# A change to a kernel

A Trainium2 kernel in raw Bass. Each change is traced through the code before it is run; then its result is given, and at the end why.

## The inputs

From the reference program:

~~~python
kernel_name = 'mk_seq_postln_d1_jaxref_r4_f3a9bd'
_drawn_inputs = setup_inputs
def setup_inputs(seed: int=0):
    np.random.seed(seed)
    _w = jnp.asarray
    def _L0_attn_setup():
        import jax, jax.numpy as jnp
        import numpy as np
        B, L, D = (2, 512, 256)
        H = 16
        DH = D // H
        def rope_tables(seq_len, dim):
            inv_freq = 1.0 / 10000.0 ** (jnp.arange(0, dim, 2, dtype=jnp.float32) / dim)
            t = jnp.arange(seq_len, dtype=jnp.float32)
            freqs = jnp.outer(t, inv_freq)
            emb = jnp.concatenate([freqs, freqs], -1)
            return (jnp.cos(emb), jnp.sin(emb))
        def rotate_half(x):
            x1, x2 = (x[..., :x.shape[-1] // 2], x[..., x.shape[-1] // 2:])
            return jnp.concatenate([-x2, x1], axis=-1)
        key = jax.random.key(seed)
        k1, k2, k3 = jax.random.split(key, 3)
        x = jax.random.normal(k1, (B, L, D), dtype=jnp.float32)
        Wqkv = jax.random.normal(k2, (D, 3 * D), dtype=jnp.float32) / np.sqrt(D)
        Wo = jax.random.normal(k3, (D, D), dtype=jnp.float32) / np.sqrt(D)
        return {'x': x, 'Wqkv': Wqkv, 'Wo': Wo}
    _L0_attn_in = _L0_attn_setup()
    def _L0_ffn_setup():
        import jax, jax.numpy as jnp
        import numpy as np
        D, H, O, E, TOPK = (256, 1024, 256, 8, 2)
        B, S = (4, 256)
        key = jax.random.key(seed)
        ks = jax.random.split(key, 12)
        std = 0.02
        return {'hidden_states': jax.random.normal(ks[0], (B, S, D), dtype=jnp.float32), 'norm_weight': jnp.ones((D,), dtype=jnp.float32), 'router_w': jax.random.normal(ks[1], (E, D), dtype=jnp.float32) * std, 'sw1': jax.random.normal(ks[2], (D, H), dtype=jnp.float32) * (1.0 / np.sqrt(D)), 'sb1': jnp.zeros((H,), dtype=jnp.float32), 'sw2': jax.random.normal(ks[3], (H, O), dtype=jnp.float32) * (1.0 / np.sqrt(H)), 'sb2': jnp.zeros((O,), dtype=jnp.float32), 'ew1': jax.random.normal(ks[4], (E, D, H), dtype=jnp.float32) * (1.0 / np.sqrt(D)), 'eb1': jnp.zeros((E, H), dtype=jnp.float32), 'ew2': jax.random.normal(ks[5], (E, H, O), dtype=jnp.float32) * (1.0 / np.sqrt(H)), 'eb2': jnp.zeros((E, O), dtype=jnp.float32)}
    _L0_ffn_in = _L0_ffn_setup()
    _d = {'L0_attn_x': _L0_attn_in['x'], 'L0_attn_Wqkv': _L0_attn_in['Wqkv'], 'L0_attn_Wo': _L0_attn_in['Wo'], 'L0_ffn_norm_weight': _L0_ffn_in['norm_weight'], 'L0_ffn_router_w': _L0_ffn_in['router_w'], 'L0_ffn_sw1': _L0_ffn_in['sw1'], 'L0_ffn_sb1': _L0_ffn_in['sb1'], 'L0_ffn_sw2': _L0_ffn_in['sw2'], 'L0_ffn_sb2': _L0_ffn_in['sb2'], 'L0_ffn_ew1': _L0_ffn_in['ew1'], 'L0_ffn_eb1': _L0_ffn_in['eb1'], 'L0_ffn_ew2': _L0_ffn_in['ew2'], 'L0_ffn_eb2': _L0_ffn_in['eb2']}
    _x0 = _d['L0_attn_x']
    _d['L0_attn_x'] = jax.random.normal(jax.random.fold_in(jax.random.key(seed), 1), (8, 512, 256), dtype=_x0.dtype)
    del _x0
    return _d
def setup_inputs(seed=0):
    import zlib
    import numpy as np
    out = dict(_drawn_inputs(seed))
    spreads = {'L0_ffn_norm_weight': (1.0, 0.2),
     'L0_ffn_sb1': (0.0, 0.1),
     'L0_ffn_sb2': (0.0, 0.1),
     'L0_ffn_eb1': (0.0, 0.1),
     'L0_ffn_eb2': (0.0, 0.1)}
    factors = {}
    for name, (base, spread) in spreads.items():
        noise = np.random.default_rng([zlib.crc32(name.encode()), seed]).standard_normal(out[name].shape)
        drawn = base * np.exp(spread * noise) if base else spread * noise
        out[name] = jnp.asarray(drawn.astype(out[name].dtype))
    for name, factor in factors.items():
        out[name] = (out[name] * factor).astype(out[name].dtype)
    return out
~~~

## The kernel

This version passes the check below. Parts that the changes do not touch are left out, as marked.

~~~python
from contextlib import ExitStack
import concourse.bass as bass
from concourse import mybir
import numpy as np
F32 = mybir.dt.float32
F32R = mybir.dt.float32r
BF16 = mybir.dt.bfloat16
U32 = mybir.dt.uint32
I32 = mybir.dt.int32
ALU = mybir.AluOpType
ACT = mybir.ActivationFunctionType
AX_X = mybir.AxisListType.X
# ... lines 13 to 28 stand in the diff
    B = T // L
    NT = L // P
    DC = D // P
    G = 4
    HG = H // G
    U = G * NT
    NG = B * HG
# ... lines 36 to 52 left out
    assert NT == HG and NG % BODY == 0 and U == 16
# ... lines 54 to 71 stand in the diff
        prob = a.sb("prob", [P, PR, L], F32)
# ... lines 73 to 90 left out
        s_w = a.sem("w_loaded")
# ... lines 92 to 94 left out
        s_xh, s_xl = a.sem("x_hi"), a.sem("x_lo")
        s_const = a.sem("constants")
# ... lines 97 to 105 left out
        s_onrm = a.sem("o_normed")
# ... lines 107 to 132 left out
        def groups(eng, period, after_loop=None, passes=PASSES):
# ... lines 134 to 146 left out
        def heads_of(t):
# ... lines 148 to 154 stand in the diff
            out_seq = attn_out.rearrange("(b t p) d -> b p t d", t=NT, p=P)
            sp.dma_start(w[:, :, :], Wqkv.rearrange("(c p) n -> p c n", p=P)).then_inc(s_w, 16)
            sp.dma_start(xt[:, 0, :, :], x_seq[0]).then_inc(s_x[0], 16)
            sp.dma_start(cos[:, :, :], rope_cos).then_inc(s_tab, 16)
            sp.dma_start(sin[:, :, :], rope_sin).then_inc(s_tab, 16)
            sp.dma_start(xt[:, 1, :, :], x_seq[1]).then_inc(s_x[1], 16)
# ... lines 161 to 182 left out
            def period(p, it):
# ... lines 184 to 187 left out
                if valid(p + 1, NG):
                    place_max(p + 1, it)
# ... lines 190 to 195 stand in the diff
                        norm.load_attention(sp, attn_out, b)
            sp.wait_ge(s_init, 8)
# ... lines 198 to 203 stand in the diff
                lambda: pool.memset(ident[:, :], 0.0),
                lambda: pool.affine_select(out=ident[:, :], in_=ident[:, :], compare_op=ALU.not_equal, fill=1.0,
                                           base=0, pattern=[[-1, P]], channel_multiplier=1),
                lambda: pool.memset(identf[:, :], 0.0),
                lambda: pool.affine_select(out=identf[:, :], in_=identf[:, :], compare_op=ALU.not_equal, fill=1.0,
                                           base=0, pattern=[[-1, P]], channel_multiplier=1),
                lambda: pool.memset(zero, 0.0),
# ... lines 211 to 216 stand in the diff
            def x_lo(b, it):
                v = b + 1
                pool.wait_ge(s_xh, v if it is None else v + it * 2)
                pool.tensor_tensor(xl[:, b % 2], xt[:, b % 2], xh[:, b % 2].bitcast(F32), ALU.subtract).then_inc(s_xl, 1)
# ... lines 221 to 393 left out
        def _(dve):
# ... lines 395 to 472 left out
            def period(p, it):
                for u in range(U):
# ... lines 475 to 488 left out
                    if u == COPY_MAX and valid(p + 1, NG):
                        copy_max(p + 1, it)
# ... lines 491 to 522 stand in the diff
        mv = a.sb("mv", [P, 4, 2], F32)
        sd = a.sb("sd", [P, 4, 4], F32)
        ms = a.sb("ms", [P, 4, 1], F32)
        sw = [a.sb(f"sw{i}", [P, SWP, 512], F32) for i in range(2)]
        psT = [a.ps(f"psT{i}", [P, 512], F32) for i in range(2)]
# ... lines 528 to 538 stand in the diff
        s_y = a.sem("residual_added")
# ... lines 540 to 545 left out
        s_xw = a.sem("x1_weighted")
# ... lines 547 to 549 left out
# ... lines 550 to 569 stand in the diff
                        sp.dma_start(w[:, :, :].rearrange("p a b -> p (a b)").rearrange("p (c n) -> p c n", n=n),
# ... lines 571 to 592 stand in the diff
                    pool.tensor_tensor(m.sw_lo[q // SWP][:, q % SWP, :], sw[q // SWP][:, q % SWP, :],
                                       m.sw_hi[q // SWP][:, q % SWP, :].bitcast(F32), ALU.subtract).then_inc(s_swl, 1)
            pool.wait_ge(s_xw, TILES)
            pool.wait_ge(s_swl, 2 * SWP)
        SLOTS = TILES + 8
        def stages(slot, lags):
# ... lines 599 to 605 stand in the diff
                    i = turn
                    b, t = i // NT, i % NT
                    if t == 0:
                        pe.wait_ge(given.s_at[b], 16)
# ... lines 610 to 633 left out
                if route is not None:
# ... lines 635 to 638 left out
                    if i >= 2:
                        pe.wait_ge(s_lcp, i - 1)
                    for c in range(DC):
                        ins = pe.matmul(psL[i % 2][:, 0:E], m.rowsT[:, c, i * P:(i + 1) * P], rw[:, c, :],
                                        start=(c == 0), stop=(c == DC - 1))
# ... lines 644 to 650 stand in the diff
# ... lines 651 to 677 left out
                if route is not None:
                    i = route
                    act.wait_ge(s_log, i + 1)
                    act.activation(m.logits[:, i, :], psL[i % 2][:, 0:E], ACT.Copy).then_inc(s_lcp, 1)
        @block.vector
        def _(dve):
            done = [0]
            def link(ins):
# ... lines 686 to 691 stand in the diff
# ... lines 692 to 694 left out
                    dve.tensor_scalar(m.acc[:, i, :], y[:, i % 4, :], mv[:, i % 4, 0:1], sd[:, i % 4, 1:2],
                                      ALU.subtract, ALU.mult).then_inc(s_x1, 1)
# ... lines 697 to 702 left out
                if proj is not None:
                    i = proj
                    b, t = i // NT, i % NT
# ... lines 706 to 715 stand in the diff
        self.parity = k % 2
        self.n = k if it is None else k + it * 2
# ... lines 718 to 731 left out
class Shared:
    def __init__(self, a, m, first, buffers=1):
        self.m, self.first, self.buffers = m, first, buffers
        self.DC, self.D = m.rowsT.shape[1], m.acc.shape[2]
        self.HC = m.sb1.shape[1]
        self.BL = 2 * P
        self.xh = a.sb("xh", [P, 2, self.DC, self.BL], F32R)
        self.xl = a.sb("xl", [P, 2, self.DC, self.BL], F32R)
        self.h32 = a.sb("h32", [P, 4, self.BL], F32)
        self.hh = [a.sb(f"hh{i}", [P, self.HC, self.BL], F32R) for i in range(buffers)]
        self.hl = [a.sb(f"hl{i}", [P, self.HC, self.BL], F32R) for i in range(buffers)]
        self.psU = [a.ps(f"psU{i}", [P, 512], F32) for i in range(4)]
        self.psD = [a.ps(f"psD{i}", [P, 2, self.D], F32) for i in range(2)]
        self.rows_hi_ready, self.rows_lo_ready = a.sem("rows_hi"), a.sem("rows_lo")
        self.up_done = a.sem("up")
        self.relu_done = a.sem("relu")
        self.hi_ready, self.lo_ready = a.sem("hidden_hi"), a.sem("hidden_lo")
        self.down_done = a.sem("down")
        self.added = a.sem("added")
# ... lines 751 to 755 left out
    def rows_hi(self, act, n):
        n.wait(act, self.up_done, self.HC, -self.HC)
        act.activation(self.xh[:, n.parity], self.rows_of(n), ACT.Copy).then_inc(self.rows_hi_ready, 1)
    def rows_lo(self, dve, n):
        n.wait(dve, self.rows_hi_ready, 1, 1)
        dve.tensor_tensor(self.xl[:, n.parity], self.rows_of(n), self.xh[:, n.parity].bitcast(F32),
                          ALU.subtract).then_inc(self.rows_lo_ready, 1)
# ... lines 763 to 790 left out
    def down(self, pe, n, part=0, parts=1):
# ... lines 792 to 796 left out
        for step in range(part * steps, (part + 1) * steps):
# ... lines 798 to 800 left out
            ps, rows = self.psD[n.parity][:, r, :], slice(r * P, (r + 1) * P)
# ... lines 802 to 806 left out
    def add(self, dve, n):
# ... lines 808 to 814 stand in the diff
    POOLED = 2
    LOOPED = (NB - 1) // 2 * 2
    BIASED = TILES // 4
    LT = m.list_tile
# ... lines 819 to 829 stand in the diff
# ... lines 830 to 838 left out
        base = a.sb("base", [P, E], F32)
        pos = a.sb("pos", [P, TILES, E], F32)
        spot = a.sb("spot", [P, 2, TILES], F32)
        past = a.sb("past", [P, NL, E], F32)
        tef = a.sb("tef", [P, NL], F32)
# ... lines 844 to 851 stand in the diff
# ... lines 852 to 855 left out
        s_sc = [a.sem(f"rows_scattered{i}") for i in range(2)]
        s_dve = a.sem("vector_chain")
        rev = mk[:, 0:E]
# ... lines 859 to 871 stand in the diff
# ... lines 872 to 879 left out
        def _(pe):
            def do(n):
                shared.up(pe, n)
                if n.is_number(RANK_AFTER):
                    pe.wait_ge(s_both, 1)
                    pe.wait_ge(s_k, 32)
                    flat = both[:, :, :].rearrange("p t e -> p (t e)")
# ... lines 887 to 892 stand in the diff
            def do(n):
                for h in range(shared.HC):
# ... lines 895 to 900 stand in the diff
        @block.vector
        def _(dve):
# ... lines 903 to 958 left out
            def do(n):
# ... lines 960 to 969 left out
# ... lines 970 to 975 stand in the diff
            shared.rows_lo(dve, Nth(2))
            shared.add(dve, Nth(0))
# ... lines 978 to 984 left out
# ... lines 985 to 990 stand in the diff
            D = m.acc.shape[2]
            pool.memset(rows[:, :, D:], 0.0).then_inc(s_put, 1)
            pool.wait_ge(s_home, 16)
            pool.wait_ge(s_put, 1)
            per_sem = TILES // 2 * 16
            for k in range(2):
# ... lines 997 to 999 left out
                else:
                    for j in range(2):
                        pool.wait_ge(s_sc[j], per_sem)
                    pool.tensor_copy(rows[:, :, D], home[:, k, :]).then_inc(s_put, 1)
                pool.wait_ge(s_put, k + 2)
                for i in range(TILES):
                    landed = k * per_sem + 16 * (i // 2)
                    if landed:
# ... lines 1008 to 1018 stand in the diff
        self.w2 = [a.sb("w2_0", [P, HID // P, D], F32)]
        self.b1 = a.sb("b1", [P, 2, HID // P], F32)
        self.b2 = a.sb("b2", [P, 2, D], F32)
        self.s_w1 = [a.sem(f"w1_loaded{i}") for i in range(2)]
        self.s_w2 = [a.sem(f"w2_loaded{i}") for i in range(2)]
# ... lines 1024 to 1029 stand in the diff
    def load_w1(self, sp, k, e):
        src = self.sources[0]
        sp.dma_start(self.w1[k][:, :, :], src[bass.ds(e, 1)].rearrange("o (c p) h -> p (o c) h", p=P)).then_inc(self.s_w1[k], 16)
    def load_b1(self, sp, k, e):
        sp.dma_start(self.b1[:, k, :], self.sources[1][bass.ds(e, 1)].rearrange("o p h -> p (o h)")).then_inc(self.s_b1[k], 16)
    def load_w2(self, sp, k, e):
        src = self.sources[2]
# ... lines 1037 to 1047 stand in the diff
    DC, HC = D // P, HID // P
    LT = m.list_tile
    NL = m.tile_expert.shape[1]
    RT = LT // P
# ... lines 1052 to 1077 stand in the diff
        s_w1h, s_w1l = a.sem("w1_hi"), a.sem("w1_lo")
# ... lines 1079 to 1083 left out
        s_y = a.sem("outputs")
        s_st = [a.sem(f"stored{i}") for i in range(2)]
# ... lines 1086 to 1090 left out
        class Tile:
            def __init__(self, n, it=None, step=2):
                self.n, self.it, self.step = n, it, step
                self.k = n % 2
                self.j = n if it is None else n + it * step
            def plus(self, d):
                return Tile(self.n + d, self.it, self.step)
            def exists(self):
                return self.it is not None or 0 <= self.n < NL
            def wait(self, eng, s, per_tile, off):
                v = per_tile * self.n + off
                if self.it is None:
                    if v > 0:
                        eng.wait_ge(s, v)
                else:
                    assert v > 0
                    eng.wait_ge(s, v + self.it * (self.step * per_tile))
            def wait_pair(self, eng, s, per_use, uses):
                v = per_use * (self.n // 2 + uses)
                if self.it is None:
                    if v > 0:
                        eng.wait_ge(s[self.k], v)
# ... lines 1113 to 1122 stand in the diff
                late, out = t.plus(-1), t.plus(-3)
                if out.exists() and not (out.it is None and out.n == 0):
                    out.wait(sp, s_y, 1, -1)
                    weights.load_b2(sp, out.k, expert_of(out))
                if t.exists():
                    t.wait(sp, s_xl, 1, -1)
                    sp.dma_start(xs[:, t.k], x_tile[bass.ds(t.j, 1)].rearrange("o p r d -> p (o r) d")).then_inc(s_x[t.k], 16)
                    if not (t.it is None and t.n == 0):
                        t.wait(sp, s_w1l, WP, -WP)
                        weights.load_w1(sp, t.k, expert_of(t))
                if late.exists() and not (late.it is None and late.n == 0):
                    e = expert_of(late)
                    late.wait(sp, s_rel, HC, -HC)
                    weights.load_b1(sp, late.k, e)
                    late.wait(sp, s_w2l, WP, -WP)
                    weights.load_w2(sp, late.k, e)
# ... lines 1139 to 1146 left out
        def periods(eng, period, step=2):
# ... lines 1148 to 1150 left out
            with eng.Fori(0, passes) as it:
                for n in range(FIRST, FIRST + step):
                    period(Tile(n, it, step))
            for n in range(FIRST + passes * step, NL):
# ... lines 1155 to 1164 stand in the diff
                                   ALU.subtract).then_inc(s_w2l, 1)
            def scatter(t):
                for r in range(RT):
                    pool.indirect_dma_start(rows_y, bass.IndirectOffsetOnAxis(ap=home[:, t.n % 4, r:r + 1], axis=0),
                                            ys[:, t.k, r, :], None).then_inc(s_st[t.k], 16)
# ... lines 1170 to 1178 left out
            periods(pool, period, 4)
# ... lines 1180 to 1190 stand in the diff
                for c in range(DC):
                    for r in range(RT):
                        ins = pe.transpose(psT[:, c, r * P:(r + 1) * P], xs[:, t.k, r, c * P:(c + 1) * P], ident[:, :])
                ins.then_inc(s_tr, 1)
            def down(t, h):
# ... lines 1196 to 1200 left out
                for r in range(RT):
                    ps, rows = psD[t.k][:, r, :], slice(r * P, (r + 1) * P)
# ... lines 1203 to 1232 left out
        def _(act):
            def rows_hi(t):
                t.wait(act, s_tr, 1, 1)
                t.wait(act, s_up, HC, -HC)
                act.activation(xh[:, t.k], psT[:, :, :], ACT.Copy).then_inc(s_xh, 1)
# ... lines 1238 to 1254 left out
            def period(t):
                up, ahead = t.plus(1), t.plus(2)
                for q in range(WP):
# ... lines 1258 to 1261 left out
                    if ahead.exists():
# ... lines 1263 to 1271 stand in the diff
            def rows_lo(t):
                t.wait(dve, s_xh, 1, 1)
                t.wait_pair(dve, s_st, 16 * RT, -1)
                dve.tensor_tensor(home[:, t.n % 4, :], xs[:, t.k, :, D], spare[:, t.k, :], ALU.max)
                dve.tensor_tensor(xl[:, t.k], psT[:, :, :], xh[:, t.k].bitcast(F32), ALU.subtract).then_inc(s_xl, 1)
# ... lines 1277 to 1293 left out
            def period(t):
                was, up, ahead = t.plus(-1), t.plus(1), t.plus(2)
                for q in range(WP):
# ... lines 1297 to 1304 left out
                    if q == 1 and ahead.exists():
# ... lines 1306 to 1318 stand in the diff
    QUADS = TILES // QT
# ... lines 1320 to 1326 stand in the diff
        st = a.sb("st", [P, R, 6], F32)
# ... lines 1328 to 1336 stand in the diff
        s_nm = a.sem("mean_scaled")
        s_o = a.sem("normed")
# ... lines 1339 to 1351 stand in the diff
                    shared.hidden_lo(pool, Nth(n), h)
                    shared.hidden_lo(pool, Nth(n), h + 1)
        @block.vector
        def _(dve):
            done = [0]
            def link(ins):
# ... lines 1358 to 1364 stand in the diff
                    i, r = slot, slot % R
# ... lines 1366 to 1376 left out
                if slot >= 2:
# ... lines 1378 to 1381 left out
                    dve.scalar_tensor_tensor(sd[:, r, 2:3], mv[:, r, 0:1], -1.0, sd[:, r, 1:2], ALU.mult, ALU.mult).then_inc(s_nm, 1)
# ... lines 1383 to 1385 left out
                if h == 0 and 2 <= n <= NB + 1:
# ... lines 1387 to 1392 stand in the diff
                        shared.up(pe, Nth(n), 2 * part, 2 * part + 2)
                    if n >= 1:
# ... lines 1395 to 1402 stand in the diff
                    shared.relu(act, Nth(n), h)
# ... lines 1404 to 1410 left out
                if slot >= 3:
# ... lines 1412 to 1414 left out
                    if j >= R:
                        act.wait_ge(s_st[r], 16 * (j // R))
                    act.activation(o[:, r, :], y[:, r, :], ACT.Identity, bias=sd[:, r, 2:3], scale=sd[:, r, 1:2]).then_inc(s_o, 1)
# ... lines 1418 to 1423 stand in the diff
                for k in range(2):
                    sp.dma_start(g[:, q % RQ, k], y_quad[k, q]).then_inc(s_g[q % RQ], 16)
            for q in range(RQ):
                load(q)
            for i in range(TILES):
# ... lines 1429 to 1432 left out
                sp.dma_start(out[i * P:(i + 1) * P, :], o[:, i % R, :]).then_inc(s_st[i % R], 16)
# ... lines 1434 to 1441 stand in the diff
        self.early_blocks = EARLY_BLOCKS
        self.acc = acc
        self.rowsT = a.sb("rowsT", [P, D // P, T], F32)
        self.sw_hi = [a.sb(f"sw{i + 1}_hi", [P, D // P * HID // 512, 512], F32R) for i in range(2)]
        self.sw_lo = [a.sb(f"sw{i + 1}_lo", [P, D // P * HID // 512, 512], F32R) for i in range(2)]
        for i, cols in enumerate((HID, D)):
            for part, t in (("hi", self.sw_hi[i]), ("lo", self.sw_lo[i])):
                v = t[:, :, :].rearrange("p a b -> p (a b)").rearrange("p (c n) -> p c n", n=cols)
                if i == 0 and part == "hi":
                    self.sw1_hi = v
                elif i == 0:
                    self.sw1_lo = v
                elif part == "hi":
                    self.sw2_hi = v
                else:
                    self.sw2_lo = v
        self.sb1 = a.sb("sb1", [P, HID // P], F32)
        self.sb2 = a.sb("sb2", [P, D], F32)
        self.logits = a.sb("logits", [P, n, E], F32)
        self.gate = a.sb("gate", [P, 2, n], F32)
        self.slot = a.sb("slot", [P, 2, n], U32)
        self.tile_expert = a.sb("tile_expert", [P, lists], I32)
def layer(nc, x, xT, Wqkv, rope_cos, rope_sin, Wo, norm_w, router_wT, sw1, sb1c, sw2, sb2,
          ew1, eb1c, ew2, eb2, tri, marks, homes, out):
    T, D = x.shape
    E = ew1.shape[0]
    LT = 256
    slots = (2 * T + E * (LT - 1)) // LT * LT
    attn = nc.dram_tensor("attn_rows", (T, D), F32, kind="Internal").ap()
# ... lines 1471 to 1485 stand in the diff
    from concourse.bass_utils import run_bass_kernel_spmd
    x = np.asarray(L0_attn_x)
    B, L, D = x.shape
    T = B * L
    x2 = np.ascontiguousarray(x.reshape(T, D))
    E, _, HID = L0_ffn_ew1.shape
    DH, LT = 16, 256
# ... lines 1493 to 1498 left out
    tri = np.triu(np.ones((P, P), np.float32), 1)
    lists = (2 * T + E * (LT - 1)) // LT
    marks = np.concatenate([
        np.arange(E, 0, -1), LT * np.arange(T // LT), np.arange(lists), np.arange(T // P) > 0,
    ]).astype(np.float32)
    marks = np.ascontiguousarray(np.broadcast_to(marks, (P, marks.size)))
    homes = np.ascontiguousarray(np.arange(SPARE + 2 * T, dtype=np.float32).reshape(-1, P).T)
# ... lines 1506 to 1509 left out
        "rope_cos": by_tile(np.cos(angles)),
        "rope_sin": by_tile(np.sin(angles) * signs),
# ... lines 1512 to 1532 left out
~~~

## The check

Each version is built for the chip and then run in the instruction-level simulator with its race detector on. The run must end, and the outputs must be finite and agree with the reference within bounds. A version can fail by a data race, a semaphore race, a deadlock, NaN or inf, wrong values, a read of memory that it has not written, or a refusal by the build. The simulator fills memory that was never written with NaN and refuses most reads of bytes that still belong to an earlier tile.

## Change 1, to the kernel above

~~~diff
--- before.py
+++ after.py
@@ -13,16 +13,24 @@
 P = 128
 HOME = 4
 SPARE = 4 * P
+class Program:
+    def __init__(self, nc, ctx):
+        self.nc, self.ctx = nc, ctx
+        self.block = ctx.enter_context(nc.Block())
+        self.ended = []
+    def after_last(self, eng):
+        for s, v in self.ended:
+            eng.wait_ge(s, v)
 class Steps:
-    def __init__(self, nc, ctx, tag):
-        self.nc, self.ctx, self.tag = nc, ctx, tag
+    def __init__(self, pr, ctx, tag):
+        self.pr, self.ctx, self.tag = pr, ctx, tag
     def sb(self, name, shape, dt):
-        return self.ctx.enter_context(self.nc.sbuf_tensor(f"{self.tag}_{name}", shape, dt))
+        return self.ctx.enter_context(self.pr.nc.sbuf_tensor(f"{self.tag}_{name}", shape, dt))
     def ps(self, name, shape, dt):
-        return self.ctx.enter_context(self.nc.psum_tensor(f"{self.tag}_{name}", shape, dt))
+        return self.ctx.enter_context(self.pr.nc.psum_tensor(f"{self.tag}_{name}", shape, dt))
     def sem(self, name):
-        return self.ctx.enter_context(self.nc.semaphore(f"{self.tag}_{name}"))
-def attention(nc, xT, Wqkv, rope_cos, rope_sin, attn_out, slots_x, norm):
+        return self.pr.ctx.enter_context(self.pr.nc.semaphore(f"{self.tag}_{name}"))
+def attention(pr, x, xT, Wqkv, rope_cos, rope_sin, Wo, norm_w, router_wT, attn_out, slots_x, norm):
     D, T = xT.shape
     DH, L = rope_cos.shape[2], P * rope_cos.shape[1]
     H = D // DH
@@ -54,18 +62,18 @@
     Q_PIECES, K_PIECES = (1, 1, 1, 2, 2, 3), (1, 2, 3, 1, 2, 1)
     assert len(Q_PIECES) == len(K_PIECES) == TERMS
     with ExitStack() as ctx:
-        a = Steps(nc, ctx, "att")
+        a = Steps(pr, ctx, "att")
         w = a.sb("w", [P, DC, 3 * D], F32)
         cos = a.sb("cos", [P, NT, DH], F32)
         sin = a.sb("sin", [P, NT, DH], F32)
-        xt = a.sb("xt", [P, 2, DC, L], F32)
+        xt = norm.spare[:, :].rearrange("p (k c l) -> p k c l", k=2, c=DC)
         wh = a.sb("wh", [P, DC, 3 * D], F32R)
         wl = a.sb("wl", [P, DC, 3 * D], F32R)
         xh = a.sb("xh", [P, 2, DC, L], F32R)
         xl = a.sb("xl", [P, 2, DC, L], F32R)
         zero = norm.acc[:, 0:8, :].rearrange("p t d -> p (t d)")
         ident = a.sb("ident", [P, P], BF16)
-        identf = a.sb("identf", [P, P], F32)
+        identf = norm.ident
         stack = a.sb("stack", [P, 2, NT, 2, H, KR], BF16)
         qk = a.sb("qk", [P, RING, 2, G, L], BF16)
         V = a.sb("V", [P, 2, NT, H, 32], F32)
@@ -148,7 +156,7 @@
             return t[:, :].rearrange("p (h d) -> p h d", d=DH)
         def terms(stack, b, t):
             return stack[:, b % 2, t].rearrange("p i h (m d) -> p (i h) m d", d=DH)
-        block = ctx.enter_context(nc.Block())
+        block = pr.block
         @block.sync
         def _(sp):
             x_seq = xT.rearrange("(c p) (b l) -> b p c l", p=P, l=L)
@@ -190,6 +198,8 @@
                 if p == NG - NT + 1:
                     sp.wait_ge(s_zero, zeroed)
                     sp.wait_ge(s_const, 2)
+                    sp.wait_ge(s_xl, B)
+                    norm.load_constants(sp, x, Wo, norm_w, router_wT)
                     for b in range(B - 1):
                         if b >= B - 3:
                             sp.wait_ge(s_ost[b % 2], 16 * (b // 2 + 1))
@@ -198,6 +208,7 @@
             groups(sp, period, passes=PASSES - 1)
             for k in range(2):
                 sp.wait_ge(s_ost[k], 16 * (B // 2))
+            norm.load_attention(sp, attn_out, B - 1)
         @block.gpsimd
         def _(pool):
             for k, step in enumerate((
@@ -211,6 +222,8 @@
                 lambda: pool.memset(V[:, :, :, :, DH + 1:], 0.0),
                 lambda: pool.memset(V[:, :, :, :, DH:DH + 1], 1.0),
                 lambda: pool.memset(qk[96:128, :, 0, :, :], 0.0),
+                lambda: pool.memset(norm.eps[:, 0:1], 1e-5),
+                lambda: pool.memset(norm.eps[:, 1:2], 1e-8),
             )):
                 step().then_inc(s_init, 1)
                 pool.wait_ge(s_init, k + 1)
@@ -491,32 +504,47 @@
             def after_loop():
                 done[0] += LINKS * BODY * (PASSES - 1)
             groups(dve, period, after_loop)
+        pr.ended = [(s_onrm, NG)]
 EARLY_BLOCKS = 11
 class NormInputs:
-    def __init__(self, nc, ctx, T, L, D):
-        a = Steps(nc, ctx, "pre")
+    def __init__(self, pr, ctx, T, L, D, E):
+        a = Steps(pr, ctx, "pre")
+        self.NT, DC = L // P, D // P
         self.acc = a.sb("acc", [P, T // P, D], F32)
+        self.ident = a.sb("ident", [P, P], F32)
+        self.eps = a.sb("eps", [P, 2], F32)
+        self.spare = a.sb("spare", [P, 2 * DC * L], F32)
         self.s_at = [a.sem(f"attention_loaded{b}") for b in range(T // L)]
-        self.NT = L // P
+        self.s_wo, self.s_w = a.sem("projection_weights"), a.sem("norm_weights")
+        self.s_xr = [a.sem(f"residual_loaded{i}") for i in range(2)]
+        def part(start, n):
+            return self.spare[:, start:start + n]
+        self.wo = part(0, DC * D).rearrange("p (c n) -> p c n", c=DC)
+        self.first_x = part(DC * D, self.NT * D).rearrange("p (t d) -> p t d", t=self.NT)
+        self.nw = part(DC * D + self.NT * D, D)
+        self.rw = part(DC * D + self.NT * D + D, DC * E).rearrange("p (c e) -> p c e", c=DC)
+    def load_constants(self, sp, x, Wo, norm_w, router_wT):
+        x_blk = x.rearrange("(b t p) d -> b p t d", t=self.NT, p=P)
+        sp.dma_start(self.wo, Wo.rearrange("(c p) n -> p c n", p=P)).then_inc(self.s_wo, 16)
+        sp.dma_start(self.first_x, x_blk[0]).then_inc(self.s_xr[0], 16)
+        sp.dma_start(self.rw, router_wT.rearrange("(c p) e -> p c e", p=P)).then_inc(self.s_w, 16)
+        sp.dma_start(self.nw, norm_w.partition_broadcast(P)).then_inc(self.s_w, 16)
     def load_attention(self, sp, attn, b):
         src = attn.rearrange("(b t p) d -> b p t d", t=self.NT, p=P)
         sp.dma_start(self.acc[:, b * self.NT:(b + 1) * self.NT, :], src[b]).then_inc(self.s_at[b], 16)
-def norm_and_route(nc, x, attn, Wo, norm_w, router_wT, sw1, sb1c, sw2, sb2, rows, given, m):
+def norm_and_route(pr, x, attn, sw1, sb1c, sw2, sb2, tri, marks, homes, lists, given, m):
     T, D = attn.shape
     DC, NT = D // P, given.NT
-    E = router_wT.shape[1]
+    E = m.logits.shape[2]
+    rows = lists.rows
     NB = T // (NT * P)
     TILES = NB * NT
     SWP = DC * sw1.shape[1] // 512
     SPLIT_FROM = 6
     with ExitStack() as ctx:
-        a = Steps(nc, ctx, "nrm")
-        ident = a.sb("ident", [P, P], F32)
-        eps = a.sb("eps", [P, 2], F32)
-        wo = a.sb("wo", [P, DC, D], F32)
-        rw = a.sb("rw", [P, DC, E], F32)
-        nw = a.sb("nw", [P, D], F32)
-        xr = a.sb("xr", [P, 2, NT, D], F32)
+        a = Steps(pr, ctx, "nrm")
+        ident, eps, wo, rw, nw = given.ident, given.eps, given.wo, given.rw, given.nw
+        xr = [given.first_x, a.sb("xr", [P, NT, D], F32)]
         aT = a.sb("aT", [P, 2, D], F32)
         y = a.sb("y", [P, 4, D], F32)
         st = a.sb("st", [P, 4, 6], F32)
@@ -528,11 +556,9 @@
         psP = [a.ps(f"psP{i}", [P, 512], F32) for i in range(2)]
         psN = [a.ps(f"psN{i}", [P, 512], F32) for i in range(2)]
         psL = [a.ps(f"psL{i}", [P, 512], F32) for i in range(2)]
-        s_wo, s_w = a.sem("projection_weights"), a.sem("weights")
+        s_wo, s_w, s_xr = given.s_wo, given.s_w, given.s_xr
         s_sw = a.sem("shared_weights")
         s_swh, s_swl = a.sem("shared_hi"), a.sem("shared_lo")
-        s_xr = [a.sem(f"residual_loaded{i}") for i in range(2)]
-        s_id = a.sem("identity")
         s_ttr = a.sem("attn_turned")
         s_tcp = a.sem("attn_copied")
         s_prj = a.sem("projected")
@@ -550,20 +576,16 @@
         s_log = a.sem("logits")
         s_lcp = a.sem("logits_copied")
         s_dve = a.sem("vector_chain")
-        block = ctx.enter_context(nc.Block())
+        block = pr.block
         @block.sync
         def _(sp):
             x_blk = x.rearrange("(b t p) d -> b p t d", t=NT, p=P)
-            sp.dma_start(wo[:, :, :], Wo.rearrange("(c p) n -> p c n", p=P)).then_inc(s_wo, 16)
-            sp.dma_start(xr[:, 0], x_blk[0]).then_inc(s_xr[0], 16)
-            sp.dma_start(rw[:, :, :], router_wT.rearrange("(c p) e -> p c e", p=P)).then_inc(s_w, 16)
-            sp.dma_start(nw[:, :], norm_w.partition_broadcast(P)).then_inc(s_w, 16)
-            given.load_attention(sp, attn, NB - 1)
+            pr.after_last(sp)
             for b in range(NB):
                 if b >= 2:
                     sp.wait_ge(s_y, NT * (b - 1))
                 if b >= 1:
-                    sp.dma_start(xr[:, b % 2], x_blk[b]).then_inc(s_xr[b % 2], 16)
+                    sp.dma_start(xr[b % 2][:, :, :], x_blk[b]).then_inc(s_xr[b % 2], 16)
                 if b == 1:
                     for w, src in ((sw[0], sw1), (sw[1], sw2)):
                         n = src.shape[1]
@@ -571,22 +593,16 @@
                                      src.rearrange("(c p) n -> p c n", p=P)).then_inc(s_sw, 16)
                     sp.dma_start(m.sb1[:, :], sb1c).then_inc(s_sw, 16)
                     sp.dma_start(m.sb2[:, :], sb2.partition_broadcast(P)).then_inc(s_sw, 16)
+                if b == 2:
+                    lists.load(sp, tri, marks, homes)
         @block.gpsimd
         def _(pool):
-            for k, step in enumerate((
-                lambda: pool.memset(ident[:, :], 0.0),
-                lambda: pool.affine_select(out=ident[:, :], in_=ident[:, :], compare_op=ALU.not_equal, fill=1.0,
-                                           base=0, pattern=[[-1, P]], channel_multiplier=1),
-                lambda: pool.memset(eps[:, 0:1], 1e-5),
-                lambda: pool.memset(eps[:, 1:2], 1e-8),
-            )):
-                step().then_inc(s_id, 1)
-                pool.wait_ge(s_id, k + 1)
+            pr.after_last(pool)
             pool.wait_ge(s_w, 32)
             pool.wait_ge(s_sw, 64)
             for i in range(TILES):
                 pool.wait_ge(s_x1, i + 1)
-                pool.tensor_tensor(rows[:, i, 0:D], m.acc[:, i, :], nw[:, :], ALU.mult).then_inc(s_xw, 1)
+                pool.tensor_tensor(rows[:, i, 0:D], m.acc[:, i, :], nw, ALU.mult).then_inc(s_xw, 1)
                 if SPLIT_FROM - 5 <= i < SPLIT_FROM - 5 + 4 * SWP and (i - SPLIT_FROM + 5) % 2 == 0:
                     q = (i - SPLIT_FROM + 5) // 2
                     pool.wait_ge(s_swh, q + 1)
@@ -599,7 +615,7 @@
             return [slot - lag if 0 <= slot - lag < TILES else None for lag in lags]
         @block.tensor
         def _(pe):
-            pe.wait_ge(s_id, 2)
+            pr.after_last(pe)
             for slot in range(SLOTS):
                 turn, proj, norm, route = stages(slot, (0, 1, 6, 7))
                 if turn is not None:
@@ -644,7 +660,7 @@
                     ins.then_inc(s_log, 1)
         @block.scalar
         def _(act):
-            act.wait_ge(s_id, 4)
+            pr.after_last(act)
             for slot in range(SLOTS):
                 turn, dev, rms, scale, norm, route = stages(slot, (0, 2, 3, 5, 6, 7))
                 if turn is not None:
@@ -686,6 +702,7 @@
                 ins.then_inc(s_dve, 1)
                 done[0] += 1
                 dve.wait_ge(s_dve, done[0])
+            pr.after_last(dve)
             for slot in range(SLOTS):
                 proj, dev, rms = stages(slot, (1, 3, 4))
                 if dev is not None:
@@ -706,10 +723,24 @@
                     if t == 0:
                         dve.wait_ge(s_xr[b % 2], 16 * (b // 2 + 1))
                     dve.wait_ge(s_prj, i + 1)
-                    dve.tensor_tensor(y[:, i % 4, :], psP[i % 2][:, 0:D], xr[:, b % 2, t, :], ALU.add).then_inc(s_y, 1)
+                    dve.tensor_tensor(y[:, i % 4, :], psP[i % 2][:, 0:D], xr[b % 2][:, t, :], ALU.add).then_inc(s_y, 1)
                     dve.wait_ge(s_y, i + 1)
                     link(dve.bn_stats(st[:, i % 4, :], y[:, i % 4, :]))
                     dve.bn_aggr(mv[:, i % 4, :], st[:, i % 4, :]).then_inc(s_var, 1)
+        pr.ended = [(s_lcp, TILES), (s_swl, 2 * SWP)]
+class DispatchInputs:
+    def __init__(self, pr, ctx, marks, T, D):
+        a = Steps(pr, ctx, "sent")
+        self.trs = a.sb("trs", [P, P], F32)
+        self.mk = a.sb("mk", [P, marks.shape[1]], F32)
+        self.home = a.sb("home", [P, 2, T // P], F32)
+        self.rows = a.sb("rows", [P, T // P, D + HOME], F32)
+        self.s_k = a.sem("constants")
+        self.s_home = a.sem("homes_loaded")
+    def load(self, sp, tri, marks, homes):
+        sp.dma_start(self.mk[:, :], marks).then_inc(self.s_k, 16)
+        sp.dma_start(self.home[:, :, :], homes[:, SPARE // P:].rearrange("p (k t) -> p k t", k=2)).then_inc(self.s_home, 16)
+        sp.dma_start(self.trs[:, :], tri).then_inc(self.s_k, 16)
 class Nth:
     def __init__(self, k, it=None, base=0):
         self.k, self.it, self.base = k, it, base
@@ -808,7 +839,7 @@
         n.wait(dve, self.down_done, 1, 1)
         acc = self.m.acc[:, bass.ds(n.n * 2 + self.first, 2), :]
         dve.tensor_tensor(acc, self.psD[n.parity][:, :, :], acc, ALU.add).then_inc(self.added, 1)
-def shared_and_dispatch(nc, tri, marks, homes, slots_x, rows, weights, m):
+def shared_and_dispatch(pr, homes, slots_x, lists, weights, m):
     TILES, E = m.logits.shape[1], m.logits.shape[2]
     NB = m.early_blocks
     RANK_AFTER = 1
@@ -819,11 +850,9 @@
     NL = m.tile_expert.shape[1]
     MOST = TILES * P // LT
     with ExitStack() as ctx:
-        a = Steps(nc, ctx, "shr")
-        trs = a.sb("trs", [P, P], F32)
+        a = Steps(pr, ctx, "shr")
+        trs, mk, home, rows = lists.trs, lists.mk, lists.home, lists.rows
         ones = a.sb("ones", [P, P], F32)
-        mk = a.sb("mk", [P, marks.shape[1]], F32)
-        home = a.sb("home", [P, 2, TILES], F32)
         prb = a.sb("prb", [P, TILES, E], F32)
         key = a.sb("key", [P, TILES, E], F32)
         oh = a.sb("oh", [P, 2, TILES, E], F32)
@@ -844,8 +873,7 @@
         shared = Shared(a, m, 0)
         psR = a.ps("psR", [P, 512], F32)
         psC = a.ps("psC", [P, 512], F32)
-        s_k = a.sem("constants")
-        s_home = a.sem("homes_loaded")
+        s_k, s_home = lists.s_k, lists.s_home
         s_put = a.sem("homes_put")
         s_sig = a.sem("probabilities")
         s_both = a.sem("experts_marked")
@@ -859,13 +887,12 @@
         thr = mk[:, E:E + MOST]
         idx = mk[:, E + MOST:E + MOST + NL]
         first = mk[:, E + MOST + NL:E + MOST + NL + TILES]
-        assert marks.shape[1] == E + MOST + NL + TILES
-        block = ctx.enter_context(nc.Block())
+        assert mk.shape[1] == E + MOST + NL + TILES
+        block = pr.block
         @block.sync
         def _(sp):
-            sp.dma_start(mk[:, :], marks).then_inc(s_k, 16)
-            sp.dma_start(home[:, :, :], homes[:, SPARE // P:].rearrange("p (k t) -> p k t", k=2)).then_inc(s_home, 16)
-            sp.dma_start(trs[:, :], tri).then_inc(s_k, 16)
+            pr.after_last(sp)
+            weights.load_spare(sp, homes)
             sp.wait_ge(s_tile, 1)
             weights.load_first(sp, m)
         def run(eng, blocks):
@@ -887,6 +914,7 @@
                     pe.matmul(psR[:, 0:TILES * E], trs[:, :], flat, start=True, stop=True)
                     pe.matmul(psC[:, 0:TILES * E], ones[:, :], flat, start=True, stop=True).then_inc(s_rank, 1)
                 shared.down(pe, n)
+            pr.after_last(pe)
             run(pe, do)
         @block.scalar
         def _(act):
@@ -895,6 +923,7 @@
                     shared.relu(act, n, h, rounded=h % 2 == 0 or n.is_number(0) or n.is_number(1))
                 if not n.is_number(NB - 1):
                     shared.rows_hi(act, n.next())
+            pr.after_last(act)
             shared.rows_hi(act, Nth(0))
             act.activation(prb[:, :, :], m.logits[:, :, :], ACT.Sigmoid).then_inc(s_sig, 1)
             run(act, do)
@@ -970,6 +999,7 @@
                 shared.add(dve, n.before())
                 if biased:
                     add_bias(n, 1)
+            pr.after_last(dve)
             shared.rows_lo(dve, Nth(0))
             choose()
             shared.rows_lo(dve, Nth(1))
@@ -985,6 +1015,7 @@
             shared.add(dve, Nth(NB - 1))
         @block.gpsimd
         def _(pool):
+            pr.after_last(pool)
             for n in range(POOLED):
                 for h in range(shared.HC):
                     shared.hidden_lo(pool, Nth(n), h)
@@ -1008,11 +1039,11 @@
                         pool.wait_ge(s_sc[i % 2], landed)
                     pool.indirect_dma_start(slots_x, bass.IndirectOffsetOnAxis(ap=m.slot[:, k, i:i + 1], axis=0),
                                             rows[:, i, :], None).then_inc(s_sc[i % 2], 16)
-            for k in range(2):
-                pool.wait_ge(s_sc[k], 2 * per_sem)
+        pr.ended = [(shared.added, NB)]
+        return [(s, TILES * 16) for s in s_sc]
 class ExpertWeights:
-    def __init__(self, nc, ctx, ew1, eb1c, ew2, eb2):
-        a = Steps(nc, ctx, "ew")
+    def __init__(self, pr, ctx, ew1, eb1c, ew2, eb2, list_tile):
+        a = Steps(pr, ctx, "ew")
         E, D, HID = ew1.shape
         self.last = E - 1
         self.w1 = [a.sb("w1_0", [P, D // P, HID], F32)]
@@ -1024,6 +1055,8 @@
         self.s_b1 = [a.sem(f"b1_loaded{i}") for i in range(2)]
         self.s_b2 = [a.sem(f"b2_loaded{i}") for i in range(2)]
         self.sources = ew1, eb1c, ew2, eb2
+        self.spare = a.sb("spare", [P, 2, list_tile // P], F32)
+        self.s_spare = a.sem("spare_loaded")
     def add_second(self, a):
         for w in (self.w1, self.w2):
             w.append(a.sb(f"w{len(w)}_{w[0].shape[1]}", [P, w[0].shape[1], w[0].shape[2]], F32))
@@ -1037,11 +1070,14 @@
         sp.dma_start(self.w2[k][:, :, :], src[bass.ds(e, 1)].rearrange("o (c p) d -> p (o c) d", p=P)).then_inc(self.s_w2[k], 16)
     def load_b2(self, sp, k, e):
         sp.dma_start(self.b2[:, k, :], self.sources[3][bass.ds(e, 1), :].to_broadcast([P, self.b2.shape[2]])).then_inc(self.s_b2[k], 16)
+    def load_spare(self, sp, homes):
+        k, r = self.spare.shape[1:]
+        sp.dma_start(self.spare[:, :, :], homes[:, 0:k * r].rearrange("p (k r) -> p k r", k=k)).then_inc(self.s_spare, 16)
     def load_first(self, sp, m):
         e = sp.value_load(m.tile_expert[0:1, 0:1], min_val=0, max_val=self.last)
         for load in (self.load_w1, self.load_b1, self.load_w2, self.load_b2):
             load(sp, 0, e)
-def experts(nc, slots_x, weights, homes, rows_y, m):
+def experts(pr, slots_x, weights, sent, ident, rows_y, m):
     w1, w2, b1, b2 = weights.w1, weights.w2, weights.b1, weights.b2
     s_w1, s_w2, s_b1, s_b2 = weights.s_w1, weights.s_w2, weights.s_b1, weights.s_b2
     D, HID = rows_y.shape[1], w1[0].shape[2]
@@ -1052,26 +1088,23 @@
     WP = HC // 2
     assert NL % 2 == 1 and RT * D == 512 and DC * LT == 512
     with ExitStack() as ctx:
-        a = Steps(nc, ctx, "exp")
+        a = Steps(pr, ctx, "exp")
+        home = a.sb("home", [P, 4, RT], U32)
+        ys = a.sb("ys", [P, 2, RT, D], F32)
         weights.add_second(a)
-        ident = a.sb("ident", [P, P], F32)
-        w1h = a.sb("w1h", [P, DC, HID], F32R)
-        w1l = a.sb("w1l", [P, DC, HID], F32R)
         w2h = a.sb("w2h", [P, HC, D], F32R)
         w2l = a.sb("w2l", [P, HC, D], F32R)
         xs = a.sb("xs", [P, 2, RT, slots_x.shape[1]], F32)
-        home = a.sb("home", [P, 4, RT], U32)
-        spare = a.sb("spare", [P, 2, RT], F32)
+        w1h = a.sb("w1h", [P, DC, HID], F32R)
+        w1l = a.sb("w1l", [P, DC, HID], F32R)
+        spare, s_spare = weights.spare, weights.s_spare
         xh = a.sb("xh", [P, 2, DC, LT], F32R)
         xl = a.sb("xl", [P, 2, DC, LT], F32R)
         hh = a.sb("hh", [P, HC, LT], F32R)
         hl = a.sb("hl", [P, HC, LT], F32R)
-        ys = a.sb("ys", [P, 2, RT, D], F32)
         psT = a.ps("psT", [P, DC, LT], F32)
         psU = [a.ps(f"psU{i}", [P, 2, LT], F32) for i in range(WP)]
         psD = [a.ps(f"psD{i}", [P, RT, D], F32) for i in range(2)]
-        s_id = a.sem("identity")
-        s_spare = a.sem("spare_loaded")
         s_x = [a.sem(f"rows_loaded{i}") for i in range(2)]
         s_tr = a.sem("rows_turned")
         s_xh, s_xl = a.sem("rows_hi"), a.sem("rows_lo")
@@ -1113,10 +1146,12 @@
                 else:
                     assert v > 0
                     eng.wait_ge(s[self.k], v + self.it * (self.step // 2 * per_use))
-        block = ctx.enter_context(nc.Block())
+        block = pr.block
         @block.sync
         def _(sp):
-            sp.dma_start(spare[:, :, :], homes[:, 0:2 * RT].rearrange("p (k r) -> p k r", k=2)).then_inc(s_spare, 16)
+            pr.after_last(sp)
+            for landed in sent:
+                sp.wait_ge(*landed)
             def expert_of(t):
                 return sp.value_load(m.tile_expert[0:1, bass.ds(t.j, 1)], min_val=0, max_val=weights.last)
             def step(t):
@@ -1155,10 +1190,7 @@
                 period(Tile(n))
         @block.gpsimd
         def _(pool):
-            pool.memset(ident[:, :], 0.0).then_inc(s_id, 1)
-            pool.wait_ge(s_id, 1)
-            pool.affine_select(out=ident[:, :], in_=ident[:, :], compare_op=ALU.not_equal, fill=1.0,
-                               base=0, pattern=[[-1, P]], channel_multiplier=1).then_inc(s_id, 1)
+            pr.after_last(pool)
             def w2_lo(t, q):
                 t.wait(pool, s_w2h, WP, q + 1)
                 pool.tensor_tensor(w2_piece(w2l, q), w2_piece(w2[t.k], q), w2_piece(w2h, q).bitcast(F32),
@@ -1180,11 +1212,9 @@
             last = Tile(NL - 1)
             last.wait(pool, s_y, 1, 1)
             scatter(last)
-            for k in range(2):
-                pool.wait_ge(s_st[k], 16 * RT * ((NL + 1 - k) // 2))
         @block.tensor
         def _(pe):
-            pe.wait_ge(s_id, 2)
+            pr.after_last(pe)
             def turn(t):
                 t.wait_pair(pe, s_x, 16, 1)
                 t.wait(pe, s_xl, 1, 0)
@@ -1263,9 +1293,10 @@
                         w1_hi(ahead, q)
                     if up.exists():
                         w2_hi(up, q)
-            rows_hi(Tile(0))
+            pr.after_last(act)
             for q in range(WP):
                 w1_hi(Tile(0), q)
+            rows_hi(Tile(0))
             periods(act, period)
         @block.vector
         def _(dve):
@@ -1306,13 +1337,16 @@
                         rows_lo(ahead)
                 if ahead.exists():
                     w1_lo(ahead, WP - 1)
+            pr.after_last(dve)
             dve.wait_ge(s_spare, 16)
-            rows_lo(Tile(0))
             for q in range(WP):
                 w1_lo(Tile(0), q)
+            rows_lo(Tile(0))
             periods(dve, period, 4)
             output(Tile(NL - 1))
-def combine(nc, rows_y, out, m):
+        pr.ended = [(s_y, NL)]
+        m.landed = [(s_st[k], 16 * RT * ((NL + 1 - k) // 2)) for k in range(2)]
+def combine(pr, rows_y, eps, out, m):
     T, D = out.shape
     TILES = T // P
     R, QT, RQ = 8, 2, 6
@@ -1320,7 +1354,7 @@
     NB = TILES // 2 - m.early_blocks
     AHEAD = 2
     with ExitStack() as ctx:
-        a = Steps(nc, ctx, "out")
+        a = Steps(pr, ctx, "out")
         g = a.sb("g", [P, RQ, 2, QT, D], F32)
         y = a.sb("y", [P, R, D], F32)
         o = a.sb("o", [P, R, D], F32)
@@ -1328,9 +1362,7 @@
         mv = a.sb("mv", [P, R, 2], F32)
         sd = a.sb("sd", [P, R, 3], F32)
         shared = Shared(a, m, 2 * m.early_blocks, buffers=2)
-        eps = a.sb("eps", [P, 1], F32)
         s_g = [a.sem(f"outputs_loaded{i}") for i in range(RQ)]
-        s_eps = a.sem("eps_set")
         s_y1 = a.sem("second_added")
         s_var = a.sem("variance")
         s_sd = a.sem("deviation")
@@ -1339,13 +1371,14 @@
         s_y = a.sem("summed")
         s_st = [a.sem(f"stored{i}") for i in range(R)]
         s_dve = a.sem("vector_chain")
-        block = ctx.enter_context(nc.Block())
+        block = pr.block
         def wait_outputs(eng, i):
             q = i // QT
             if i % QT == 0:
                 eng.wait_ge(s_g[q % RQ], 32 * (q // RQ + 1))
         @block.gpsimd
         def _(pool):
+            pr.after_last(pool)
             for slot in range(TILES + 2):
                 n, h = divmod(2 * (slot - 1), shared.HC)
                 if 0 <= n < NB:
@@ -1358,7 +1391,7 @@
                 ins.then_inc(s_dve, 1)
                 done[0] += 1
                 dve.wait_ge(s_dve, done[0])
-            dve.memset(eps[:, :], 1e-5).then_inc(s_eps, 1)
+            pr.after_last(dve)
             shared.rows_lo(dve, Nth(0))
             for slot in range(TILES + 2):
                 if slot < TILES:
@@ -1387,6 +1420,7 @@
                     shared.add(dve, Nth(n - 2))
         @block.tensor
         def _(pe):
+            pr.after_last(pe)
             for n in range(NB + 1):
                 for part in range(4):
                     if n < NB:
@@ -1395,8 +1429,8 @@
                         shared.down(pe, Nth(n - 1), part, 4)
         @block.scalar
         def _(act):
+            pr.after_last(act)
             shared.rows_hi(act, Nth(0))
-            act.wait_ge(s_eps, 1)
             for slot in range(TILES + 3):
                 n, h = divmod(2 * slot, shared.HC)
                 if n < NB:
@@ -1418,6 +1452,9 @@
         @block.sync
         def _(sp):
             y_quad = rows_y[SPARE:].rearrange("(k q t p) d -> k q p t d", k=2, t=QT, p=P)
+            pr.after_last(sp)
+            for landed in m.landed:
+                sp.wait_ge(*landed)
             def load(q):
                 if q >= RQ:
                     sp.wait_ge(s_y, QT * (q - RQ + 1))
@@ -1434,8 +1471,8 @@
             for r in range(R):
                 sp.wait_ge(s_st[r], 16 * (TILES // R))
 class Carried:
-    def __init__(self, nc, ctx, acc, T, D, E, HID, list_tile):
-        a = Steps(nc, ctx, "all")
+    def __init__(self, pr, ctx, acc, T, D, E, HID, list_tile):
+        a = Steps(pr, ctx, "all")
         n = T // P
         self.list_tile = list_tile
         lists = (2 * T + E * (list_tile - 1)) // list_tile
@@ -1471,15 +1508,18 @@
     slots_x = nc.dram_tensor("slots_x", (slots, D + HOME), F32, kind="Internal").ap()
     rows_y = nc.dram_tensor("rows_y", (SPARE + 2 * T, D), F32, kind="Internal").ap()
     with ExitStack() as ctx:
-        given = NormInputs(nc, ctx, T, P * rope_cos.shape[1], D)
-        attention(nc, xT, Wqkv, rope_cos, rope_sin, attn, slots_x, given)
-        m = Carried(nc, ctx, given.acc, T, D, E, sw1.shape[1], LT)
-        weights = ExpertWeights(nc, ctx, ew1, eb1c, ew2, eb2)
-        with nc.sbuf_tensor("all_rows", [P, T // P, D + HOME], F32) as rows:
-            norm_and_route(nc, x, attn, Wo, norm_w, router_wT, sw1, sb1c, sw2, sb2, rows, given, m)
-            shared_and_dispatch(nc, tri, marks, homes, slots_x, rows, weights, m)
-        experts(nc, slots_x, weights, homes, rows_y, m)
-        combine(nc, rows_y, out, m)
+        pr = Program(nc, ctx)
+        given = NormInputs(pr, ctx, T, P * rope_cos.shape[1], D, E)
+        attention(pr, x, xT, Wqkv, rope_cos, rope_sin, Wo, norm_w, router_wT, attn, slots_x, given)
+        m = Carried(pr, ctx, given.acc, T, D, E, sw1.shape[1], LT)
+        with ExitStack() as until_used:
+            weights = ExpertWeights(pr, until_used, ew1, eb1c, ew2, eb2, LT)
+            with ExitStack() as until_sent:
+                lists = DispatchInputs(pr, until_sent, marks, T, D)
+                norm_and_route(pr, x, attn, sw1, sb1c, sw2, sb2, tri, marks, homes, lists, given, m)
+                sent = shared_and_dispatch(pr, homes, slots_x, lists, weights, m)
+            experts(pr, slots_x, weights, sent, given.ident, rows_y, m)
+        combine(pr, rows_y, given.eps, out, m)
 def kernel(L0_attn_x, L0_attn_Wqkv, L0_attn_Wo, L0_ffn_norm_weight, L0_ffn_router_w, L0_ffn_sw1, L0_ffn_sb1,
            L0_ffn_sw2, L0_ffn_sb2, L0_ffn_ew1, L0_ffn_eb1, L0_ffn_ew2, L0_ffn_eb2):
     import concourse.bacc as bacc
~~~

### Trace

1. Hunks in order.
- `Program` holds one block for all phases. `after_last` waits on `pr.ended`. Semaphores move to `pr.ctx`, while SBUF and PSUM stay with each phase.
- Attention: `xt` becomes a view of `norm.spare`, `identf` becomes `norm.ident`, and two eps memsets join the `s_init` chain. `load_constants` is issued at `p == NG - NT + 1`, and block B-1 is loaded at the end.
- Norm: `ident`, `eps`, `wo`, `rw`, `nw` and the first `xr` come from `given`; `s_id` goes.
- `DispatchInputs` holds `trs`, `mk`, `home`, `rows`; the first three are loaded at b == 2.
- Dispatch: pool's closing `s_sc` waits become `sent`.
- Experts: `spare` moves to `weights`, tiles are reordered, and `w1_hi`/`w1_lo` come before `rows_hi`/`rows_lo`.
- Combine: shared `eps`; `m.landed` on sync; weights are freed before it.

2. Constants inside `spare`. It has 2·2·512 = 2048 floats. `wo` takes 0..511, `first_x` 512..1535, `nw` 1536..1791, `rw` 1792..1807. No overlap, in bounds. Could the loads overwrite a live `xt`? B = 8 and NG = 32, so they are issued at p = 29 after `sp.wait_ge(s_xl, B)`. The printed `x_lo` reads `xt` and `xh` and increments once per batch, so 8 means both the rounding and the subtraction of batch 7 are done. That batch is consumed by groups 28..31, so its projection does not need sync's later steps of p = 29. Closed for the printed readers.

3. Identity and eps. The printed steps are `ident` (2), `identf` (2), `zero`, `V` (2), `qk`: eight, matching `sp.wait_ge(s_init, 8)`. The eps steps are 9 and 10, so older thresholds keep their meaning. Who orders eps before norm's Sqrt? Pool waits `s_init` to 10 before its `x_lo`, whose results feed the groups of every batch after the first, counted in `s_onrm`. Closed by `pool.wait_ge(s_init, k + 1)`. Combine's eps operand line is left out; column 0 holds the same 1e-5.

4. Attention to norm. `s_onrm` at 32 covers the compute engines, but the last output store is then still in flight, and only sync waits `s_ost` for it. Which norm writes do not pass through sync? PE's first turn needs `s_at[0]`, loaded earlier, so `aT`, `y` and the small statistics can be written at once. `rows` cannot: pool waits `s_sw` 64, issued by sync after `s_ost`. `sw`, `xr` and the lists are DMA by sync too. `rowsT` starts where attention's `w`, `wh`, `wl` lie.
The norm tiles begin 68288 + 18528 + 34432 = 121248 bytes past the constants; `aT` is at about 125344 and `y` ends near 131488. Attention there has 34.75 KiB up to `ident`, then `stack` (48 KiB if KR = 96), `qk` at 8 KiB per ring slot, and 16 KiB of `V`. With a ring of 4, `V` ends near 131 KiB, above `y`. The staging declaration and RING are left out, so its address cannot be fixed; this stays a possible race, not a shown one.

5. Norm to dispatch. `ended` is `s_lcp` 32 and `s_swl` 8. The last logits copy follows PE's route, which follows the norm stage and the `y` statistics. Pool's splits run for i = 1, 3, .., 15, q = 0..7, eight increments. `psL` is last read by the copy itself. `sw` is last read by pool's subtraction. Closed.

6. Dispatch to experts. `added` reaching NB follows all up, relu, hidden and down work; DVE's choosing is before it in a chain of links. The scatter DMAs still read `rows`. Each semaphore gets 16 tiles × 16 × 2 = 512 = `TILES * 16`; sync waits both before loading any `xs`.
Do other engines write over `rows` first? From the end of `weights`, `rows` spans 1152..34432. Experts place `home` at 0, `ys` 32..4128, the second `w1` 4128..12320, second `w2` ..20512, `w2h` ..28704, `w2l` ..36896, `xs` ..41056, then `w1h`, `w1l`.
The early `w1_hi(Tile(0))` and `w1_lo` land above 41056, off `rows`. Act then meets `t.wait(act, s_tr, 1, 1)`, which needs `s_x`, which needs `sent`; only afterwards can it write `w2h`. DVE's `home` write waits `s_xh` 1. Pool's `w2l` waits `s_w2h`. `ys` and the second weights come later or from sync. The reordering closes this one.

7. Deadlock in the new start? `w1_hi` waits the load sync issued during dispatch; `w1_lo` waits `w1_hi`; PE's turn of tile 0 has `s_xl` threshold 0; `rows_hi` has threshold -8 on `s_up`. Neither engine waits for something placed behind it. `spare` is loaded in dispatch and DVE still waits `s_spare` 16.

8. Experts to combine. `s_y` 39 is the last output; the scatters of `ys` may be in flight, with `home` as indices. Combine starts at the old weights: `g` is 6·2·2·256·4 = 24576 bytes, while `home` and `ys` lie at 18528..22656, wholly under `g`. `g` is written only by sync, after `m.landed`: tiles 20 and 19, 640 and 608 increments. `y`, `o` and the rest lie above 24576, over consumed weights. `rows_y` is read after the same waits. Closed.

9. Space in experts, in bytes. Constants: 32768 + 512 + 32 + 8192 = 41504 (eps padded). Carried: 32768 + 32768 + 32 + 1024 + 1024 + 256 + 256 + 160 = 68288. Weights: 8192 + 8192 + 64 + 2048 + 32 = 18528. Experts: 82016 (41056 up to `xs`, then 16384 + 8192 + 16384). Sum 210336. The Trainium skill's SBUF page gives 224 − 16, about 208 KiB usable; about 2,500 remain. Dispatch grows by under 9 KiB: 162752 + 28672 for `Shared` leaves about 21,400 for small tiles, which is roomy for those printed; the rest are left out. Combine is about 196 KB.

10. Semaphores now live to the end. A rough guess over all tags is near 170; the Trainium skill's overview gives the 256 on the core, of which some are reserved. Not a full count, but likely with room.

11. Operands. `nw` is a [P, 256] view; `xr[b % 2][:, t, :]` works for both the view and the tensor; `first_x` is reloaded at b = 2 only after `s_y` 4. DRAM: the final `attn` load follows both `s_ost` waits; pool's scatter into `slots_x` follows `s_home`, which sync loads after `s_zero`.

12. Weighing. No certain failure was found. The riskiest access is the overwrite of `rows` while scatters read it, closed by `sp.wait_ge(*landed)` through `s_x`, `s_tr` and `s_xh`. The remaining doubt is the attention staging buffer of step 4, a possible race. The forecast is a pass.

Verdict before the run: it passes the check (chance of passing: 79 in 100).

### Result

The version passed the check. It also gave the right result on a Trainium2 chip.

## Why change 1 passed

A near version failed with a data race:

~~~text
RaceCondition: Single-core race (core 0)
WRITE(out_hl0) without proper synchronization with prior op READ(exp_home) that updates exp_stored1 to 592, but this WRITE only waited on exp_stored1 >= 576.
Prior Instruction I-9467 :  PL DMACopy out=[dt.float32@rows_y_set:[[256, 8704], [1, 256]]] in=[dt.float32@exp_ys_set+512:[[1024, 128], [1, 256]], dt.uint32@exp_home_set+2:[[8, 128], [1, 1]], R[Pool_last_index_9465]] queue=qPoolDynamic mode=Copy oob_is_err=True cce_op=AluOpType.bypass single_packet=False ant_dge_precooked=False  update:S[exp_stored1]+=16
[cut]
~~~

From that version to this one:

~~~diff
--- before.py
+++ after.py
@@ -1090,4 +1090,6 @@
     with ExitStack() as ctx:
         a = Steps(pr, ctx, "exp")
+        home = a.sb("home", [P, 4, RT], U32)
+        ys = a.sb("ys", [P, 2, RT, D], F32)
         weights.add_second(a)
         w2h = a.sb("w2h", [P, HC, D], F32R)
@@ -1096,5 +1098,4 @@
         w1h = a.sb("w1h", [P, DC, HID], F32R)
         w1l = a.sb("w1l", [P, DC, HID], F32R)
-        home = a.sb("home", [P, 4, RT], U32)
         spare, s_spare = weights.spare, weights.s_spare
         xh = a.sb("xh", [P, 2, DC, LT], F32R)
@@ -1102,5 +1103,4 @@
         hh = a.sb("hh", [P, HC, LT], F32R)
         hl = a.sb("hl", [P, HC, LT], F32R)
-        ys = a.sb("ys", [P, 2, RT, D], F32)
         psT = a.ps("psT", [P, DC, LT], F32)
         psU = [a.ps(f"psU{i}", [P, 2, LT], F32) for i in range(WP)]
~~~

The easiest place to break is the hand-over from the experts to `combine`. The removed `pool.wait_ge(s_st[k], ...)` used to end the scatters before anything followed. Now `pr.ended = [(s_y, NL)]` only says the last outputs are computed, while scatters may still read `home` and `ys`. Those waits survive in `m.landed`, which only combine's sync queue meets.

So every byte that a scatter may still read must lie under a tile that is first written behind sync's wait on `m.landed`, directly or through sync's loads, or clear of combine's tiles. Declared first, `home` and `ys` occupy 18528 to 22656 from the start of the weights. That is inside `g` (24576 bytes), which sync loads after `sp.wait_ge(*landed)` reaches 640 and 608.

In the near version `home` came after `w1l`, at 71840 to 71872. Combine's `hl0` covers 69984 to 78176, and it is written (likely by Pool's `hidden_lo`) behind `s_y` but not behind `m.landed`. Hence the message: `WRITE(out_hl0)` against `READ(exp_home)`, 592 needed and 576 waited. The unfinished read is row block 0 of tile 37, the last odd tile (37 % 4 = 1, `exp_home_set+2`). There `ys` lay at 96448 to 100544, beyond combine's end at 86368, so only `home` was hit.

The deciding rule comes from the message: a compute engine's overwrite of bytes that a scatter reads must be ordered after that scatter's completion, here `exp_stored1` at 592.

The trace in hindsight. The forecast was right. Step 8 decided it: `home` and `ys` under `g`, and `g` behind `m.landed`; 640, 608 and 24576 recount correctly. Its phrase "y, o and the rest lie above 24576, over consumed weights" is false: combine's tiles run to 86368 and also cover expert `xs`, `xh`, `xl` and part of `hh`, all consumed by `s_y` 39.

Step 12 ranks the overwrite of `rows` as riskiest, whereas the near run failed on `home`. Step 8's "written only by sync" and step 4's "only sync waits `s_ost`" rest on left-out lines. Step 4's staging address needs RING and KR, and step 10's "near 170" is a guess. The pass settles step 4's doubt for the simulator and shows that the space and the semaphores suffice.

To carry over. When a phase's closing DMA waits move to one queue of the next phase, compute where each buffer those DMAs still read (index tiles included) falls in the next layout, and check that only writes behind that queue's wait reach it.
